# A change to a kernel

A Trainium2 kernel in raw Bass. Each change is traced through the code before it is run; then its result is given, and at the end why.

## The inputs

The reference program's inputs, by name, type and shape:

~~~text
x: float32 [64, 128, 256]
ctx_1024: float32 [64, 128, 256]
g_xattn: float32 [2]
g_ffn: float32 [2]
L0_xattn_W_qkv: float32 [256, 768]
L0_xattn_W_proj: float32 [256, 256]
L0_xattn_b_proj: float32 [256]
L0_ffn_router_w: float32 [8, 256]
L0_ffn_w1: float32 [8, 256, 1024]
L0_ffn_b1: float32 [8, 1024]
L0_ffn_w2: float32 [8, 1024, 256]
L0_ffn_b2: float32 [8, 256]
L1_xattn_wq: float32 [256, 256]
L1_xattn_wk: float32 [256, 256]
L1_xattn_wv: float32 [256, 256]
L1_xattn_wo: float32 [256, 256]
L1_ffn_gate_W: float32 [256, 4]
L1_ffn_gate_b: float32 [4]
L1_ffn_W1: float32 [4, 256, 256]
L1_ffn_b1: float32 [4, 256]
L1_ffn_g1: float32 [4, 256]
L1_ffn_be1: float32 [4, 256]
L1_ffn_W2: float32 [4, 256, 256]
L1_ffn_b2: float32 [4, 256]
L1_ffn_g2: float32 [4, 256]
L1_ffn_be2: float32 [4, 256]
~~~

## The kernel

This version passes the check below. Parts that the changes do not touch are left out, as marked.

~~~python
from contextlib import ExitStack
import concourse.bass as bass
from concourse import mybir
P = 128
ALU = mybir.AluOpType
ACT = mybir.ActivationFunctionType
AX_X = mybir.AxisListType.X
F32 = mybir.dt.float32
F32R = mybir.dt.float32r
BF16 = mybir.dt.bfloat16
I32 = mybir.dt.int32
U32 = mybir.dt.uint32
LN_EPS = 1e-5
class At:
    def __init__(self, pair, off, span=2):
        if isinstance(pair, int):
            pair, off = 0, span * pair + off
        self.pair, self.off, self.span = pair, off, span
    def __add__(self, n):
        return At(self.pair, self.off + n, self.span)
    def __sub__(self, n):
        return At(self.pair, self.off - n, self.span)
    @property
    def known(self):
        return isinstance(self.pair, int)
    @property
    def begun(self):
        return not self.known or self.off >= 0
    @property
    def at_edge(self):
        return self.known and self.off >= 0
    @property
    def parity(self):
        return self.off % 2
    def times(self, n, plus=0):
        return self.pair * (self.span * n) + (self.off * n + plus)
    def ring(self, count, n, plus=0):
        assert self.known or self.span % count == 0
        return self.pair * (self.span // count * n) + ((self.off // count) * n + plus)
    def within(self, count):
        return not self.known or 0 <= self.off < count
class Signal:
    def __init__(self, sem, per=1, base=0):
        self.sem, self.per, self.base = sem, per, base
    def after(self, batches):
        return Signal(self.sem, self.per, self.base + batches * self.per)
    def of(self, b):
        return self.sem
    def at(self, b, nth=None):
        return b.times(self.per, self.base + (self.per if nth is None else nth))
class Arrival:
    def __init__(self, sems, per=1, base=0):
        self.sems, self.per, self.base = sems, per, base
    def after(self, batches):
        return Arrival(self.sems, self.per, self.base + batches // len(self.sems) * 16 * self.per)
    def of(self, b):
        return self.sems[b.off % len(self.sems)]
    def at(self, b):
        return b.ring(len(self.sems), 16 * self.per, self.base + 16 * self.per)
# ... lines 60 to 73 left out
def flamingo_gated(nc, x, ctx_in, consts, gates, wq, wk, wv, wp, b_proj, router, w1_0, b1_0, w2_0, b2_0,
                   gate_w, gate_w_first, w1_1, w1_first_1, b2_1, g1_1, be1_1, w2_1, g2_1, be2_1, out):
    B, S, D = x.shape
    C = D // P
    H = 16
    DH = D // H
    N = B * S
    E0 = w1_0.shape[0]
    F0 = b1_0.shape[2] * P
    FC = F0 // P
    CAP = -(-3 * N // (2 * E0))
    G = 256
    GT = G // P
    BLOCKS = CAP // G
    NH = (N - E0) // G + E0
    OUT_BLOCKS = (E0 - 1) * BLOCKS + NH
    E1 = w1_1.shape[2]
    SOFT = float(DH) ** -0.5
    HP = 4
    FAR = float(1 << 20)
    assert S == P and C == 2 and DH == 16 and CAP % G == 0 and B % 8 == 0
    LEAD, TAIL, WARM, SPAN = 4, (13, 6), 16, 8
    CH = 4
    ATTENTION_WORDS = 18432
    QK_AT, PROB_AT = 7950, 12558
    PARTS = 4
    ZERO_PARTS = 12
    LAST_WEIGHTS, LAST_SPLIT = 2, 7
    F_AFTER = 67
    FIRST_WEIGHTS, FIRST_SPLIT, SPLIT_PARTS = 1, 5, 8
    assert E0 * CAP // P % ZERO_PARTS == 0
    es = ExitStack()
    with es:
        def sb(name, shape, dt=F32):
            return es.enter_context(nc.sbuf_tensor(name, shape, dt))
        def sem(name):
            return es.enter_context(nc.semaphore(name))
        def signal(name, per=1):
            return Signal(sem(name), per)
        def arrival(name, per=1, ring=2):
            return Arrival([sem(f"{name}_{n}") for n in range(ring)], per)
        x1_d = nc.dram_tensor("x1_d", (B, S, D), F32, kind="Internal").ap()
        x2_d = nc.dram_tensor("x2_d", (B, S, D), F32, kind="Internal").ap()
        x3_d = nc.dram_tensor("x3_d", (B, S, D), F32, kind="Internal").ap()
        slots_d = nc.dram_tensor("slots_d", (E0 * CAP, D), F32, kind="Internal").ap()
        eo_d = nc.dram_tensor("eo_d", (OUT_BLOCKS * G, D), F32, kind="Internal").ap()
        ps = es.enter_context(nc.psum_tensor("ps", [P, 8, 512], F32))
# ... lines 121 to 134 left out
        at = 288
# ... lines 136 to 163 left out
        def psb(name, shape, dt=F32):
            return phase.enter_context(nc.sbuf_tensor(name, shape, dt))
# ... lines 166 to 273 left out
        b2_hl = psb("b2_hl", [P, E1, D], F32R)
        ones2 = psb("ones2", [P, P], F32R)
# ... lines 276 to 278 left out
        be2_in = psb("be2_in", [P, D])
# ... lines 280 to 298 left out
        gw8_t = psb("gw8_t", [P, 2, P])
        h_st = psb("h_st", [P, E1, 6])
# ... lines 301 to 314 left out
        def signals(prefix, arrivals, counts):
            named = {name: arrival(prefix + name, per) for name, per in arrivals.items()}
            named.update({name: signal(prefix + name, per) for name, per in counts.items()})
            return named
# ... lines 319 to 329 left out
        y1 = {k: v if k in only_second else v.after(B) for k, v in attention.items()}
# ... lines 331 to 353 left out
        def pick(t, b):
            if b.known:
                return t[b.off]
            v = t[bass.ds(b.times(1), 1)]
            return v.rearrange("a p n -> p (a n)") if len(t.shape) == 3 else v.rearrange("a p t n -> p (a t) n")
        def token(t, b, n=1):
            return t[:, b.off:b.off + n] if b.known else t[:, bass.ds(b.times(1), n)]
        def chunk(b):
            assert b.off % CH == 0 and b.span % CH == 0
            return At(b.pair, b.off // CH, b.span // CH)
        def row(t, b):
            if b.known:
                return t[b.off]
            return t[bass.ds(b.times(1), 1)].rearrange("a p n -> p (a n)")
        block = es.enter_context(nc.Block())
        @block.sync
        def _(sp):
# ... lines 371 to 376 left out
            def expert_at(g):
                return sp.value_load(expert_of[0:1, g.off:g.off + 1], min_val=0, max_val=E0 - 1) if g.off else 0
            def block_at(g):
                return sp.value_load(block_of[0:1, g.off:g.off + 1], min_val=0, max_val=E0 * BLOCKS - 1) if g.off else 0
            def out_at(g):
                return sp.value_load(out_of[0:1, g.off:g.off + 1], min_val=0, max_val=OUT_BLOCKS - 1) if g.off else 0
            def weights(g):
                if (g - 2).begun:
                    sp.wait_ge(z["wh_done"].of(g - 2), z["wh_done"].at(g - 2))
                    sp.wait_ge(z["wl_done"].of(g - 2), z["wl_done"].at(g - 2))
                e = bass.ds(expert_at(g), 1)
                raw = w_raws[g.parity]
                sp.dma_start(raw[:, 0:C * F0], w1_0[e].rearrange("e p c f -> p (e c f)")).then_inc(z["w_came"].of(g), 16)
                sp.dma_start(raw[:, C * F0:2 * C * F0], w2_0[e].rearrange("e p c f -> p (e c f)")).then_inc(z["w_came"].of(g), 16)
                if (g - 3).begun:
                    sp.wait_ge(z["eo_done"].of(g - 3), z["eo_done"].at(g - 3))
                sp.dma_start(b1_in[:, g.off % 3, :], b1_0[e].rearrange("e p c -> p (e c)")).then_inc(z["w_came"].of(g), 16)
                sp.dma_start(b2_in[:, g.off % 3, :], b2_0[e].rearrange("e p c -> p (e c)")).then_inc(z["w_came"].of(g), 16)
            def layer1_weights():
                sp.wait_ge(s_padded, 3)
                for dst, src in ((w1f, w1_1), (w2f, w2_1), (gw_in, gate_w), (gw_first, gate_w_first), (w1_first, w1_first_1), (b2_raw, b2_1), (g1_in, g1_1),
                                 (be1_in, be1_1), (g2_in, g2_1), (be2_in, be2_1)):
                    sp.dma_start(dst[0:E1] if dst is be2_in else dst[:], src).then_inc(s_fw, 16)
            def attention_weights(n):
                for dst, src in ((w_q, wq), (w_k, wk), (w_vp, wv)):
                    sp.dma_start(dst[:], src[n]).then_inc(s_w[n], 16)
            def fstep(s):
                b = s + 4
                if b.within(B):
                    if (b - 8).begun:
                        sp.wait_ge(f["summed"].of(b - 8), f["summed"].at(b - 8))
                    if s.known and s.off < B + TAIL[1] - F_AFTER:
                        sp.wait_ge(y1["x1_stored"].of(b), y1["x1_stored"].at(b))
                    sp.dma_start(x3[:, b.off % 8, :], row(x3_d, b)).then_inc(f["x3_came"].of(b), 16)
                b = s - 4
                if b.within(B):
                    sp.wait_ge(f["mix"].of(b), f["mix"].at(b))
                    sp.dma_start(row(out, b), x4[:, b.parity, :]).then_inc(f["x4_stored"].of(b), 16)
            for n in range(2):
# ... lines 416 to 422 left out
                def step(s):
# ... lines 424 to 439 left out
                    if b.within(B):
                        sp.wait_ge(y["x1_done"].of(b), y["x1_done"].at(b))
                        sp.dma_start(row(dst_d, b), x1[:, b.off % 4, :]).then_inc(y["x1_stored"].of(b), 16)
                    if n == 0 and s.known and 0 <= s.off < ZERO_PARTS:
# ... lines 444 to 465 left out
                    def slots(g):
                        if (g - 3).begun:
                            sp.wait_ge(z["g_turned"].of(g - 3), z["g_turned"].at(g - 3))
                        sp.dma_start(xg[:, g.off % 3], slots_v[bass.ds(block_at(g), 1)].rearrange("g p t d -> p (g t) d"))\
                            .then_inc(z["xg_came"].of(g), 16)
# ... lines 471 to 491 left out
        def _(pool):
            def carrier():
                nc.gpsimd.tensor_tensor(pool_tick[:], neg_half[0:1], neg_half[0:1], ALU.mult)
# ... lines 495 to 499 left out
            def fstep(s):
                b = s - 2
                if b.within(B):
                    st = f["k_rstd"]
                    pool.wait_ge(f["k_stats"].of(b), f["k_stats"].at(b))
                    if (b - 1).begun:
                        pool.wait_ge(f["u_done"].of(b - 1), f["u_done"].at(b - 1))
                    nc.gpsimd.tensor_tensor(k_rs[:, 0, :], k_mv[:, :, 1], eps.to_broadcast([P, E1]), ALU.add).then_inc(st.sem, 1)
                    pool.wait_ge(st.of(b), st.at(b, 1))
                    nc.gpsimd.tensor_tensor(k_rs[:, 1, :], k_rs[:, 0, :], neg_half.to_broadcast([P, E1]), ALU.pow).then_inc(st.sem, 1)
                    pool.wait_ge(f["gwt_done"].of(b), f["gwt_done"].at(b))
                    pool.wait_ge(st.of(b), st.at(b, 2))
                    nc.gpsimd.tensor_tensor(k_rw[:], k_rs[:, 1, :], gw8[:, b.parity, 0:E1], ALU.mult).then_inc(st.sem, 1)
                b = s + 1
                if b.within(B):
                    st = f["rstd"]
                    pool.wait_ge(f["st"].of(b), f["st"].at(b))
                    if (b - 1).begun:
                        pool.wait_ge(f["xf_done"].of(b - 1), f["xf_done"].at(b - 1))
                    nc.gpsimd.tensor_tensor(frs[:, 0:1], fmv[:, 1:2], eps, ALU.add).then_inc(st.sem, 1)
                    pool.wait_ge(st.of(b), st.at(b, 1))
                    nc.gpsimd.tensor_tensor(frs[:, 1:2], frs[:, 0:1], neg_half, ALU.pow).then_inc(st.sem, 1)
                    pool.wait_ge(st.of(b), st.at(b, 2))
                    nc.gpsimd.tensor_tensor(frs[:, 2:3], fmv[:, 0:1], frs[:, 1:2], ALU.mult).then_inc(st.sem, 1)
                    pool.wait_ge(st.of(b), st.at(b, 3))
                    nc.gpsimd.tensor_tensor(frs[:, 3:4], frs[:, 2:3], neg_one, ALU.mult).then_inc(st.sem, 1)
                b = s - 1
                if b.within(B):
                    pool.wait_ge(f["gate_mix"].of(b), f["gate_mix"].at(b))
                    if (b - 2).begun:
                        pool.wait_ge(f["gw_turned"].of(b - 2), f["gw_turned"].at(b - 2))
                    nc.gpsimd.tensor_tensor(gw8[:, b.parity, 0:E1], gwa[:], gwb[:], ALU.add).then_inc(f["gwt_done"].sem, 1)
                b = s - 2
                if b.within(B):
                    pool.wait_ge(f["u_done"].of(b), f["u_done"].at(b))
                    if (b - 1).begun:
                        pool.wait_ge(f["summed"].of(b - 1), f["summed"].at(b - 1))
                    nc.gpsimd.tensor_tensor(u2s[:], u2g[:, 0:2, :], u2g[:, 2:4, :], ALU.add).then_inc(f["halved"].sem, 1)
                b = s
                if b.within(B):
                    st = f["h_rstd"]
                    pool.wait_ge(f["h_stats"].of(b), f["h_stats"].at(b))
                    if (b - 1).begun:
                        pool.wait_ge(f["z_act"].of(b - 1), f["z_act"].at(b - 1))
                    nc.gpsimd.tensor_tensor(h_rs[:, 0, :], h_mv[:, :, 1], eps.to_broadcast([P, E1]), ALU.add).then_inc(st.sem, 1)
                    pool.wait_ge(st.of(b), st.at(b, 1))
                    nc.gpsimd.tensor_tensor(h_rs[:, 1, :], h_rs[:, 0, :], neg_half.to_broadcast([P, E1]), ALU.pow).then_inc(st.sem, 1)
                b = s - 2
                if b.within(B):
                    pool.wait_ge(f["halved"].of(b), f["halved"].at(b))
                    nc.gpsimd.tensor_tensor(u2t[:], u2s[:, 0, :], u2s[:, 1, :], ALU.add).then_inc(f["summed"].sem, 1)
                    pool.wait_ge(f["summed"].of(b), f["summed"].at(b, 1))
                    nc.gpsimd.tensor_tensor(rest[:, b.parity, :], u2t[:], x3[:, b.off % 8, :], ALU.add).then_inc(f["summed"].sem, 1)
                b = s - 3
                if b.within(B):
                    pool.wait_ge(f["summed"].of(b), f["summed"].at(b))
                    pool.wait_ge(f["mixed_done"].of(b), f["mixed_done"].at(b))
                    if (b - 2).begun:
                        pool.wait_ge(f["x4_stored"].of(b - 2), f["x4_stored"].at(b - 2))
                    nc.gpsimd.tensor_tensor(x4[:, b.parity, :], rest[:, b.parity, :], mixed[:, b.parity, :], ALU.add).then_inc(f["mix"].sem, 1)
            for n in range(2):
                y = sy[n]
                def masked(dst, src):
                    return nc.gpsimd.tensor_tensor(dst, src.unsqueeze(2).to_broadcast([P, 2, 2, P]),
                                                   head_mask.unsqueeze(1).unsqueeze(3).to_broadcast([P, 2, 2, P]), ALU.mult)
                def rstd(stats, mv, rs, steps, b):
                    pool.wait_ge(stats.of(b), stats.at(b))
                    if (b - 1).begun:
                        pool.wait_ge(steps.of(b - 1), steps.at(b - 1))
                    nc.gpsimd.tensor_tensor(rs[:, 0:1], mv[:, 1:2], eps, ALU.add).then_inc(steps.sem, 1)
                    pool.wait_ge(steps.of(b), steps.at(b, 1))
                    nc.gpsimd.tensor_tensor(rs[:, 1:2], rs[:, 0:1], neg_half, ALU.pow).then_inc(steps.sem, 1)
                def step(s):
                    b = s + 1
                    if b.within(B):
                        if (b - 1).begun:
                            pool.wait_ge(y["xh_done"].of(b - 1), y["xh_done"].at(b - 1))
                        rstd(y["n1_stats"], mv1, rs1, y["n1_rstd"], b)
                    b = s - 5
                    if n == 0 and b.within(B):
                        if (b - 1).begun:
                            pool.wait_ge(y["xh2_done"].of(b - 1), y["xh2_done"].at(b - 1))
                        rstd(y["n2_stats"], mv2, rs2, y["n2_rstd"], b)
                    b = s + 3
                    if n == 1 and b.within(B):
                        if (b - 4).begun:
                            pool.wait_ge(y["x2_done"].of(b - 4), y["x2_done"].at(b - 4))
                        nc.gpsimd.tensor_copy(slot_in[:, b.off % 4, :], token(slot_all, b)).then_inc(y["slot_read"].sem, 1)
                        pool.wait_ge(y["slot_read"].of(b), y["slot_read"].at(b))
                        if not b.known:
                            carrier()
                        pool.indirect_dma_start(
                            out=y_in[:, b.off % 4, :], out_offset=None, in_=eo_d[0:E0 * CAP, :],
                            in_offset=bass.IndirectOffsetOnAxis(ap=slot_in[:, b.off % 4, 0:1], axis=0),
                            bounds_check=E0 * CAP - 1, oob_is_err=False).then_inc(y["y_came"].of(b), 16)
                    b = s - 1
                    if n == 0 and b.within(B):
                        pool.wait_ge(y["xh_done"].of(b), y["xh_done"].at(b))
                        if b.known and b.off == 0:
                            pool.wait_ge(s_bias, 1)
                        nc.gpsimd.tensor_tensor(x_in[:, b.off % 8, :], x_in[:, b.off % 8, :], bp_g[:], ALU.add)\
                            .then_inc(y["res_biased"].sem, 1)
                    b = s - 4
                    if b.within(B):
                        pool.wait_ge(y["o_t_done"].of(b), y["o_t_done"].at(b))
# ... lines 605 to 625 left out
                    if n == 0 and b.within(B):
# ... lines 627 to 632 left out
                        pool.indirect_dma_start(
                            out=slots_d, out_offset=bass.IndirectOffsetOnAxis(ap=slot_s[:, chunk(b - j).parity, j:j + 1], axis=0),
                            in_=xh2[:, b.off % 8, :], in_offset=None,
                            bounds_check=E0 * CAP - 1, oob_is_err=False).then_inc(y["scattered"].of(b), 16)
                    if n == 1 and s.known and s.off >= F_AFTER - 4:
                        fstep(At(0, s.off - F_AFTER))
# ... lines 639 to 646 left out
        def _(act):
# ... lines 648 to 652 left out
            def fstep(s):
                b = s + 1
                if b.within(B):
                    act.wait_ge(f["rstd"].of(b), f["rstd"].at(b))
                    if (b - 8).begun:
                        act.wait_ge(f["mixed_done"].of(b - 8), f["mixed_done"].at(b - 8))
                    nc.scalar.activation(xf[:, b.off % 8, 0:D], x3[:, b.off % 8, :], ACT.Identity, scale=frs[:, 1:2], bias=frs[:, 3:4])\
                        .then_inc(f["xf_done"].sem, 1)
                    act.wait_ge(f["x_turned"].of(b), f["x_turned"].at(b))
                    if (b - 2).begun:
                        act.wait_ge(f["gates_done"].of(b - 2), f["gates_done"].at(b - 2))
                    nc.scalar.activation(xft_hi[:, b.parity].rearrange("p c k -> p (c k)"), ps[:, 0, 0:D], ACT.Copy)\
                        .then_inc(f["x_hi_done"].sem, 1)
                b = s
                if b.within(B):
                    act.wait_ge(f["h_rstd"].of(b), f["h_rstd"].at(b))
                    if (b - 2).begun:
                        act.wait_ge(f["z_turned"].of(b - 2), f["z_turned"].at(b - 2))
                    for e in range(E1):
                        nc.scalar.activation(z1[:, b.parity, e, :], ps[:, 2 + e // 2, (e % 2) * D:(e % 2 + 1) * D], ACT.Copy,
                                             scale=h_rs[:, 1, e:e + 1]).then_inc(f["z_act"].sem, 1)
                    act.wait_ge(f["gate_steps"].of(b), f["gate_steps"].at(b))
                    if (b - 1).begun:
                        act.wait_ge(f["gate_mix"].of(b - 1), f["gate_mix"].at(b - 1))
                    nc.scalar.activation(gexp[:], gdiff[:], ACT.Exp).then_inc(f["gexp_done"].sem, 1)
                b = s - 2
                if b.within(B):
                    act.wait_ge(f["gw_turned"].of(b), f["gw_turned"].at(b))
                    if (b - 2).begun:
                        act.wait_ge(f["be_done"].of(b - 2), f["be_done"].at(b - 2))
                    nc.scalar.activation(gw8_t[0:E1, b.parity, :], ps[0:E1, 1, 0:P], ACT.Copy).then_inc(f["gw_t_done"].sem, 1)
                b = s
                if b.within(B):
                    if (b - 2).begun:
                        act.wait_ge(f["down1_done"].of(b - 2), f["down1_done"].at(b - 2))
                    for e in range(E1):
                        if e % 2 == 0:
                            act.wait_ge(f["z_turned"].of(b), f["z_turned"].at(b, e // 2 + 1))
                        for c in range(C):
                            nc.scalar.activation(a_t[:, b.parity, e, c, :], ps[:, 4 + e // 2, (e % 2 * 2 + c) * P:(e % 2 * 2 + c + 1) * P],
                                                 ACT.Relu, scale=g1_in[:, e, c:c + 1], bias=be1_in[:, e, c:c + 1])\
                                .then_inc(f["a_done"].sem, 1)
            for n in range(2):
# ... lines 696 to 698 left out
                def step(s):
# ... lines 700 to 767 left out
                    if n == 0 and s.known and FIRST_SPLIT <= s.off < FIRST_SPLIT + SPLIT_PARTS:
# ... lines 769 to 771 left out
                        nc.scalar.activation(w_hl[:, 0, 0, cols], w_raw0[:, cols], ACT.Copy)\
                            .then_inc(s_first_hi if k < SPLIT_PARTS - 1 else z["wh_done"].sem, 1 if k < SPLIT_PARTS - 1 else PARTS)
                    if n == 1 and s.off == LAST_SPLIT:
                        act.wait_ge(s_fw, 16 * 10)
                        nc.scalar.activation(be2_in[0:E1], be2_in[0:E1], ACT.Copy, scale=g_t[0:E1, 3:4]).then_inc(s_fset, 1)
                    if n == 1 and s.off == LAST_SPLIT + 12:
                        act.wait_ge(s_fset2, 8)
# ... lines 779 to 797 left out
                if n == 0:
                    def split_weights(g):
                        act.wait_ge(z["w_came"].of(g), z["w_came"].at(g))
                        if (g - 2).begun:
                            act.wait_ge(z["down_done"].of(g - 2), z["down_done"].at(g - 2))
                        for k in range(PARTS):
                            cols = slice(k * 4096 // PARTS, (k + 1) * 4096 // PARTS)
                            nc.scalar.activation(w_hl[:, g.parity, 0, cols], w_raws[g.parity][:, cols], ACT.Copy).then_inc(z["wh_done"].sem, 1)
                    def turned(g):
                        for c in range(C):
                            act.wait_ge(z["g_turned"].of(g), z["g_turned"].at(g, c + 1))
                            if c == 0:
                                if (g - 2).begun:
                                    act.wait_ge(z["up_done"].of(g - 2), z["up_done"].at(g - 2))
                            nc.scalar.activation(xgt_hi[:, g.parity, c, :], ps[:, 6 + c, 0:G], ACT.Copy)\
                                .then_inc(z["xg_hi_done"].sem, 1)
                    act.wait_ge(sy[0]["slots_steps"].of(last_chunk), sy[0]["slots_steps"].at(last_chunk))
                    turned(At(0, 0))
                    for n_g in range(NH):
# ... lines 817 to 819 left out
                        for fc in range(FC):
                            act.wait_ge(z["up_done"].of(g), z["up_done"].at(g, fc + 1))
                            if fc >= 4:
                                act.wait_ge(z["hid_lo_done"].of(g), z["hid_lo_done"].at(g, fc - 3))
                            elif (g - 1).begun:
                                act.wait_ge(z["hid_lo_done"].of(g - 1), z["hid_lo_done"].at(g - 1, FC - 3 + fc))
                            nc.scalar.activation(hid[:, fc % 4, :], ps[:, 2 + fc % 4, 0:G], ACT.Gelu,
                                                 bias=b1_in[:, g.off % 3, fc:fc + 1]).then_inc(z["hid_done"].sem, 1)
                            if fc % 2 == 1:
                                if fc == 1 and (g - 1).begun:
                                    act.wait_ge(z["down_done"].of(g - 1), z["down_done"].at(g - 1))
                                act.wait_ge(z["hid_done"].of(g), z["hid_done"].at(g, fc + 1))
                                nc.scalar.activation(hid_hi[:, fc, :], hid[:, fc % 4, :], ACT.Copy).then_inc(z["hid_hi_made"].sem, 1)
                        if (g + 1).within(NH):
                            turned(g + 1)
                            split_weights(g + 1)
            run_steps(act, B, 4, 4, 11, fstep, SPAN, start=B + TAIL[1] - F_AFTER)
        @block.tensor
        def _(pe):
            pe.wait_ge(s_cst, 48)
            pe.wait_ge(s_cst2, 4)
            pe.wait_ge(s_set, 3)
            def fstep(s):
                b = s
                if b.within(B):
                    pe.wait_ge(f["x_lo_done"].of(b), f["x_lo_done"].at(b))
                    if (b - 1).begun:
                        pe.wait_ge(f["z_act"].of(b - 1), f["z_act"].at(b - 1))
                    for half in range(2):
                        dst = ps[:, 2 + half, :]
                        two = slice(2 * half, 2 * half + 2)
                        for c in range(C):
                            for xt, w in ((xft_hi, w1_hi), (xft_hi, w1_lo), (xft_lo, w1_hi)):
                                mm = pe.matmul(dst, xt[:, b.parity, c, :], w[:, c, two, :].rearrange("p e n -> p (e n)"),
                                               start=(c == 0 and w is w1_hi and xt is xft_hi), stop=(c == C - 1 and xt is xft_lo))
                        mm.then_inc(f["up1_done"].sem, 1)
                b = s - 3
                if b.within(B):
                    pe.wait_ge(f["gw_t_done"].of(b), f["gw_t_done"].at(b))
                    if (b - 1).begun:
                        pe.wait_ge(f["mixed_done"].of(b - 1), f["mixed_done"].at(b - 1))
                    if (b + 2).within(B):
                        pe.wait_ge(f["gates_read"].of(b + 2), f["gates_read"].at(b + 2))
                    pe.matmul(ps[:, 1, 256:512], gw8_t[:, b.parity, :], be2_in[:], start=True, stop=True).then_inc(f["be_done"].sem, 1)
                b = s
                if b.within(B):
                    if (b - 1).begun:
                        pe.wait_ge(f["gates_read"].of(b - 1), f["gates_read"].at(b - 1))
                    if (b - 3).begun:
                        pe.wait_ge(f["gw_t_done"].of(b - 3), f["gw_t_done"].at(b - 3))
                    if (b - 4).begun:
                        pe.wait_ge(f["mixed_done"].of(b - 4), f["mixed_done"].at(b - 4))
                    for c in range(C):
                        pe.matmul(ps[:, 1, 128:128 + 2 * E1], xft_hi[:, b.parity, c, :], gw_hl[:, c].rearrange("p h e -> p (h e)"),
                                  start=(c == 0), stop=False, skip_group_check=True)
                        mm = pe.matmul(ps[:, 1, 128:128 + E1], xft_lo[:, b.parity, c, :], gw_hl[:, c, 0, :],
                                       start=False, stop=(c == C - 1), skip_group_check=True)
                    mm.then_inc(f["gates_done"].sem, 1)
                b = s + 1
                if b.within(B):
                    pe.wait_ge(f["xf_done"].of(b), f["xf_done"].at(b))
                    if (b - 1).begun:
                        pe.wait_ge(f["x_lo_done"].of(b - 1), f["x_lo_done"].at(b - 1))
                    for c in range(C):
                        mm = pe.transpose(ps[:, 0, c * P:(c + 1) * P], xf[:, b.off % 8, c * P + 1:(c + 1) * P + 1], ident)
                    mm.then_inc(f["x_turned"].sem, 1)
                b = s - 1
                if b.within(B):
                    if (b - 1).begun:
                        pe.wait_ge(f["u_done"].of(b - 1), f["u_done"].at(b - 1))
                    else:
                        pe.wait_ge(y1["x1_done"].of(At(0, B - 1)), y1["x1_done"].at(At(0, B - 1)))
                    for e in range(E1):
                        if e % 2 == 0:
                            pe.wait_ge(f["a_done"].of(b), f["a_done"].at(b, 4 * (e // 2) + 4))
                        dst = ps[:, 6 + e // 2, (e % 2) * D:(e % 2 + 1) * D]
                        if e % 2 == 0:
                            pe.matmul(ps[:, 6 + e // 2, :], ones2[:], b2_hl[:, e:e + 2, :].rearrange("p e n -> p (e n)"),
                                      start=True, stop=False, skip_group_check=True)
                        for c in range(C):
                            mm = pe.matmul(dst, a_t[:, b.parity, e, c, :], w2f[:, e, c, :], start=False, stop=True, skip_group_check=True)
                        if e % 2 == 1:
                            mm.then_inc(f["down1_done"].sem, 1)
                b = s - 2
                if b.within(B):
                    pe.wait_ge(f["k_rstd"].of(b), f["k_rstd"].at(b))
                    if (b + 2).within(B):
                        pe.wait_ge(f["gates_read"].of(b + 2), f["gates_read"].at(b + 2))
                    if (b - 1).begun:
                        pe.wait_ge(f["mixed_done"].of(b - 1), f["mixed_done"].at(b - 1))
                    pe.transpose(ps[0:E1, 1, 0:P], gw8[:, b.parity, :], ident).then_inc(f["gw_turned"].sem, 1)
                b = s
                if b.within(B):
                    if (b - 1).begun:
                        pe.wait_ge(f["a_done"].of(b - 1), f["a_done"].at(b - 1))
                    for e in range(E1):
                        if e % 2 == 0:
                            pe.wait_ge(f["z_act"].of(b), f["z_act"].at(b, e + 2))
                        for c in range(C):
                            mm = pe.transpose(ps[:, 4 + e // 2, (e % 2 * 2 + c) * P:(e % 2 * 2 + c + 1) * P],
                                              z1[:, b.parity, e, c * P:(c + 1) * P], ident)
                        if e % 2 == 1:
                            mm.then_inc(f["z_turned"].sem, 1)
            for n in range(2):
# ... lines 924 to 926 left out
                def scores_turned(b):
                    p = b.parity
                    for j in range(HP):
                        r0 = 32 * j
                        pe.matmul(scores[:, j, :], ones_r[r0:r0 + 32, :], nmax_x[r0:r0 + 32, p].rearrange("p a k -> p (a k)"),
                                  start=True, stop=False, skip_group_check=True)
                    pe.wait_ge(y["qm_done"].of(b), y["qm_done"].at(b))
                    for hf in range(2):
                        for j in range(HP):
                            r0 = 32 * j
                            mm = pe.matmul(scores[:, j, hf * 256:(hf + 1) * 256], qk[r0:r0 + 32, b.off % 4, 2 + hf, :],
                                           qm[r0:r0 + 32, p, hf, :, :].rearrange("p m k -> p (m k)"),
                                           start=False, stop=True, skip_group_check=True)
                    mm.then_inc(y["s2_done"].sem, 1)
                def max_scores(b):
# ... lines 942 to 955 left out
                def step(s):
# ... lines 957 to 967 left out
                    if b.within(B):
# ... lines 969 to 971 left out
                        if (b - 2).begun:
                            pe.wait_ge(y["x1_done"].of(b - 2), y["x1_done"].at(b - 2))
                        elif (b - 1).begun:
                            pe.wait_ge(y["o_pad_done"].of(b - 1), y["o_pad_done"].at(b - 1))
# ... lines 976 to 989 left out
                    def projections(w, part, src):
                        for m in range(C):
                            for c in range(C):
                                mm = pe.matmul(b5[:, (part + m) * P:(part + m + 1) * P], w[:, c, m * P:(m + 1) * P],
                                               src[:, c, :], start=(c == 0), stop=(c == C - 1))
                        return mm
# ... lines 996 to 1025 left out
                    if n == 0:
                        counts = (s - 10).off % CH == 0 and (s - 10).within(B)
                        routes = (s - 6).within(B)
                        if (counts or routes) and not (s - 3).within(B):
                            if (s - 5).within(B):
                                pe.wait_ge(y["x1_done"].of(s - 5), y["x1_done"].at(s - 5))
                            else:
                                pe.wait_ge(y["lg_read"].of(s - 7), y["lg_read"].at(s - 7))
# ... lines 1034 to 1059 left out
                    if b.within(B):
                        pe.wait_ge(y["o_lo_done"].of(b), y["o_lo_done"].at(b))
                        if not (b + 1).within(B):
                            pe.wait_ge(y["x1_done"].of(b - 1), y["x1_done"].at(b - 1))
                        if b.known and b.off == 0:
                            pe.wait_ge(s_wp[n], 3)
# ... lines 1066 to 1089 left out
                if n == 0:
                    pe.wait_ge(sy[0]["slots_steps"].of(last_chunk), sy[0]["slots_steps"].at(last_chunk))
                    def turn(g):
                        pe.wait_ge(z["xg_came"].of(g), z["xg_came"].at(g))
                        if (g - 1).begun:
                            pe.wait_ge(z["xg_lo_done"].of(g - 1), z["xg_lo_done"].at(g - 1))
                        for c in range(C):
                            for t in range(GT):
                                mm = pe.transpose(ps[:, 6 + c, t * P:(t + 1) * P], xg[:, g.off % 3, t, c * P:(c + 1) * P], ident)
                            mm.then_inc(z["g_turned"].sem, 1)
                    turn(At(0, 0))
                    for n_g in range(NH):
# ... lines 1102 to 1121 left out
                        for fc in range(FC):
                            pe.wait_ge(z["hid_lo_done"].of(g), z["hid_lo_done"].at(g, fc + 1))
                            at = C * F0 + fc * D
                            for i in range(GT):
# ... lines 1126 to 1128 left out
                                for ht, w in ((hid_hi, 0), (hid_hi, 1), (hid_lo, 0)):
                                    mm = pe.matmul(ps[:, q, i * D:(i + 1) * D], ht[:, fc, i * P:(i + 1) * P], w_hl[:, q, w, at:at + D],
                                                   start=(fc == 0 and i == 0 and k == 0), stop=(fc == FC - 1 and k == 2), skip_group_check=True)
                                    k += 1
                        mm.then_inc(z["down_done"].sem, 1)
            run_steps(pe, B, 4, 4, 11, fstep, SPAN, start=B + TAIL[1] - F_AFTER)
        @block.vector
        def _(dve):
            def carrier():
                dve.memset(dve_tick[:], 0.0)
# ... lines 1139 to 1146 left out
            dve.wait_ge(s_tanh, 1)
            def stats(banks, st, sig, done, b, half):
                dve.wait_ge(done.of(b), done.at(b, half + 1))
                for e in (2 * half, 2 * half + 1):
                    nc.vector.bn_stats(st[:, e, :], ps[:, banks + half, (e % 2) * D:(e % 2 + 1) * D]).then_inc(sig.sem, 1)
            def stats_in_all(st, mv, sig, b):
                dve.wait_ge(sig.of(b), sig.at(b, E1))
                if not b.known:
                    carrier()
                for e in range(E1):
                    nc.vector.bn_aggr(mv[:, e, :], st[:, e, :]).then_inc(sig.sem, 1)
            def fstep(s):
                b = s - 1
                if b.within(B):
                    gm = f["gate_mix"]
                    dve.wait_ge(f["gexp_done"].of(b), f["gexp_done"].at(b))
                    if (b - 1).begun:
                        dve.wait_ge(f["gwt_done"].of(b - 1), f["gwt_done"].at(b - 1))
                    nc.vector.tensor_scalar(gsum[:], gexp[:], 1.0, None, ALU.add).then_inc(gm.sem, 1)
                    dve.wait_ge(gm.of(b), gm.at(b, 1))
                    nc.vector.reciprocal(gw[:, 0:1], gsum[:]).then_inc(gm.sem, 1)
                    dve.wait_ge(gm.of(b), gm.at(b, 2))
                    nc.vector.tensor_scalar(gw[:, 1:2], gexp[:], gw[:, 0:1], None, ALU.mult).then_inc(gm.sem, 1)
                    nc.vector.tensor_scalar(gwa[:], iota_e[:, 0:E1], gidx[:, 0:1], gw[:, 0:1], ALU.is_equal, ALU.mult).then_inc(gm.sem, 1)
                    dve.wait_ge(gm.of(b), gm.at(b, 3))
                    nc.vector.tensor_scalar(gwb[:], iota_e[:, 0:E1], gidx[:, 1:2], gw[:, 1:2], ALU.is_equal, ALU.mult).then_inc(gm.sem, 1)
                b = s - 2
                if b.within(B):
                    dve.wait_ge(f["k_rstd"].of(b), f["k_rstd"].at(b))
                    if (b - 1).begun:
                        dve.wait_ge(f["halved"].of(b - 1), f["halved"].at(b - 1))
                    for e in range(E1):
                        nc.vector.scalar_tensor_tensor(out=u2g[:, e, :], in0=ps[:, 6 + e // 2, (e % 2) * D:(e % 2 + 1) * D],
                                                       scalar=k_rw[:, e:e + 1], in1=g2_in[:, e, :],
                                                       op0=ALU.mult, op1=ALU.mult).then_inc(f["u_done"].sem, 1)
                b = s
                if b.within(B):
                    stats(2, h_st, f["h_stats"], f["up1_done"], b, 0)
                    stats(2, h_st, f["h_stats"], f["up1_done"], b, 1)
                    stats_in_all(h_st, h_mv, f["h_stats"], b)
                    dve.wait_ge(f["gates_done"].of(b), f["gates_done"].at(b))
                    nc.vector.tensor_copy(gpart[:], ps[:, 1, 128 + E1:128 + 2 * E1]).then_inc(f["gates_half"].sem, 1)
                    dve.wait_ge(f["gates_half"].of(b), f["gates_half"].at(b))
                    nc.vector.tensor_tensor(gpad[:, b.parity, 0:E1], ps[:, 1, 128:128 + E1], gpart[:], ALU.add).then_inc(f["gates_read"].sem, 1)
                b = s - 3
                if b.within(B):
                    dve.wait_ge(f["be_done"].of(b), f["be_done"].at(b))
                    if (b - 2).begun:
                        dve.wait_ge(f["mix"].of(b - 2), f["mix"].at(b - 2))
                    nc.vector.scalar_tensor_tensor(out=mixed[:, b.parity, :], in0=xf[:, b.off % 8, 0:D], scalar=g_t[:, 3:4],
                                                   in1=ps[:, 1, 256:512], op0=ALU.mult, op1=ALU.add).then_inc(f["mixed_done"].sem, 1)
                b = s
                if b.within(B):
                    gs = f["gate_steps"]
                    dve.wait_ge(f["gates_read"].of(b), f["gates_read"].at(b))
                    if not b.known:
                        carrier()
                    nc.vector.max(gtop[:], gpad[:, b.parity, :]).then_inc(gs.sem, 1)
                    dve.wait_ge(gs.of(b), gs.at(b, 1))
                    if not b.known:
                        carrier()
                    nc.vector.max_index(gtopi[:], gtop[:], gpad[:, b.parity, :]).then_inc(gs.sem, 1)
# ... lines 1209 to 1214 left out
                if b.within(B):
                    dve.wait_ge(f["x_hi_done"].of(b), f["x_hi_done"].at(b))
                    nc.vector.tensor_tensor(xft_lo[:, b.parity].rearrange("p c k -> p (c k)"), ps[:, 0, 0:D],
                                            xft_hi[:, b.parity].rearrange("p c k -> p (c k)"), ALU.subtract).then_inc(f["x_lo_done"].sem, 1)
                b = s - 1
                if b.within(B):
                    stats(6, k_st, f["k_stats"], f["down1_done"], b, 0)
                b = s + 2
                if b.within(B):
# ... lines 1224 to 1235 left out
            for n in range(2):
# ... lines 1237 to 1239 left out
                def step(s):
                    b = s - 1
                    if b.within(B):
# ... lines 1243 to 1245 left out
                        nc.vector.tensor_reduce(nmax[:, b.parity, :, 0:4], scores.rearrange("p a (r k) -> p a r k", k=P),
                                                AX_X, ALU.max, negate=True).then_inc(y["max_done"].sem, 1)
                    b = s + 1
                    if b.within(B):
# ... lines 1250 to 1338 left out
                    if b.within(B):
# ... lines 1340 to 1344 left out
                        res = x_in if n == 0 else x2
                        nc.vector.tensor_tensor(x1[:, b.off % 4, :], b6[:, 0:D], res[:, b.off % 8, :], ALU.add).then_inc(y["x1_done"].sem, 1)
                    b = s + 3
                    if n == 1 and b.within(B):
# ... lines 1349 to 1353 left out
                    if n == 0 and b.within(B):
                        dve.wait_ge(y["x1_done"].of(b), y["x1_done"].at(b))
                        nc.vector.bn_stats(st2[:], x1[:, b.off % 4, :]).then_inc(y["n2_stats"].sem, 1)
                        dve.wait_ge(y["n2_stats"].of(b), y["n2_stats"].at(b, 1))
# ... lines 1358 to 1402 left out
                    if n == 1 and s.off == LAST_SPLIT + 5:
                        dve.wait_ge(s_fset2, 4)
                        nc.vector.tensor_scalar(w1_mean[:], w1_mean[:], 1.0 / D, None, ALU.mult).then_inc(s_fset2, 1)
                        nc.vector.tensor_tensor(gw_in[:], gw_in[:], gw_first[:], ALU.subtract).then_inc(s_fset2, 1)
                        nc.vector.tensor_scalar(ones2[0:2], ident[0:2, :], 0.0, 1.0, ALU.mult, ALU.add).then_inc(s_fset2, 1)
                    if n == 1 and s.off == LAST_SPLIT + 8:
                        dve.wait_ge(s_fset2, 5)
# ... lines 1410 to 1451 left out
                    if n == 1 and s.off == LAST_SPLIT + 35:
                        nc.vector.memset(gw8_t[:], 0.0).then_inc(s_fset2, 1)
                        dve.wait_ge(s_fset2, 23)
                        nc.vector.scalar_tensor_tensor(out=b2_hl[0:2].rearrange("p e n -> p (e n)"),
# ... lines 1456 to 1466 left out
                if n == 0:
# ... lines 1468 to 1489 left out
                    def split_weights(g):
                        if (g - 2).begun:
                            dve.wait_ge(z["down_done"].of(g - 2), z["down_done"].at(g - 2))
                        for k in range(PARTS):
                            cols = slice(k * 4096 // PARTS, (k + 1) * 4096 // PARTS)
                            dve.wait_ge(z["wh_done"].of(g), z["wh_done"].at(g, k + 1))
                            nc.vector.tensor_tensor(w_hl[:, g.parity, 1, cols], w_raws[g.parity][:, cols], w_hl[:, g.parity, 0, cols],
                                                    ALU.subtract).then_inc(z["wl_done"].sem, 1)
                    def turned(g):
                        for c in range(C):
                            dve.wait_ge(z["xg_hi_done"].of(g), z["xg_hi_done"].at(g, c + 1))
                            if c == 0:
                                if (g - 2).begun:
                                    dve.wait_ge(z["up_done"].of(g - 2), z["up_done"].at(g - 2))
                            nc.vector.tensor_tensor(xgt_lo[:, g.parity, c, :], ps[:, 6 + c, 0:G], xgt_hi[:, g.parity, c, :],
                                                    ALU.subtract).then_inc(z["xg_lo_done"].sem, 1)
                    turned(At(0, 0))
                    for n_g in range(NH):
# ... lines 1508 to 1525 left out
                        for i in range(GT):
                            nc.vector.tensor_tensor(eo[:, g.parity, i, :], ps[:, g.parity, i * D:(i + 1) * D], b2_in[:, g.off % 3, :], ALU.add)\
                                .then_inc(z["eo_done"].sem, 1)
                    nc.vector.memset(b2_hl[:].bitcast(F32), 0.0).then_inc(s_padded, 1)
                    nc.vector.memset(ones2[:].bitcast(F32), 0.0).then_inc(s_padded, 1)
                    nc.vector.memset(be2_in[:], 0.0).then_inc(s_padded, 1)
                    dve.wait_ge(s_padded, 3)
            run_steps(dve, B, 4, 4, 11, fstep, None, start=B + TAIL[1] - F_AFTER)
# ... lines 1534 to 1555 left out
def _lay_out(i):
    import numpy as np
    B = i["x"].shape[0]
    a = {k: np.asarray(v) for k, v in i.items()}
    def rows(w):
        return w.reshape(-1, 128, w.shape[-1]).transpose(1, 0, 2)
    def by_score_order(w):
        return w.reshape(2, 4, 2, 16, -1).transpose(1, 0, 2, 3, 4).reshape(w.shape)
    def rows_then(w, last):
        return np.concatenate([w[1:], last[None, :]])
    def first_rows(w):
        return np.concatenate([np.broadcast_to(w[0:1], (255, w.shape[1])), np.zeros((1, w.shape[1]), w.dtype)])
# ... lines 1568 to 1594 left out
def kernel(**inputs):
# ... lines 1596 to 1601 left out
    for name, a in _lay_out(inputs).items():
        arrays[f"in_{name}_dram"] = a
        args[name] = nc.dram_tensor(f"in_{name}_dram", a.shape, _mybir.dt.from_np(a.dtype), kind="ExternalInput").ap()
    shape = _np.asarray(inputs["x"]).shape
    out = nc.dram_tensor("out_0_dram", shape, _mybir.dt.float32, kind="ExternalOutput").ap()
# ... lines 1607 to 1610 left out
~~~

## The check

Each version is built for the chip and then run in the instruction-level simulator with its race detector on. The run must end, and the outputs must be finite and agree with the reference within bounds. A version can fail by a data race, a semaphore race, a deadlock, NaN or inf, wrong values, a read of memory that it has not written, or a refusal by the build. The simulator fills memory that was never written with NaN and refuses most reads of bytes that still belong to an earlier tile.

## Change 1, to the kernel above

~~~diff
--- before.py
+++ after.py
@@ -580,7 +580,7 @@
                         if (b - 1).begun:
                             pool.wait_ge(y["xh2_done"].of(b - 1), y["xh2_done"].at(b - 1))
                         rstd(y["n2_stats"], mv2, rs2, y["n2_rstd"], b)
-                    b = s + 3
+                    b = s + 4
                     if n == 1 and b.within(B):
                         if (b - 4).begun:
                             pool.wait_ge(y["x2_done"].of(b - 4), y["x2_done"].at(b - 4))
@@ -853,14 +853,6 @@
                                 mm = pe.matmul(dst, xt[:, b.parity, c, :], w[:, c, two, :].rearrange("p e n -> p (e n)"),
                                                start=(c == 0 and w is w1_hi and xt is xft_hi), stop=(c == C - 1 and xt is xft_lo))
                         mm.then_inc(f["up1_done"].sem, 1)
-                b = s - 3
-                if b.within(B):
-                    pe.wait_ge(f["gw_t_done"].of(b), f["gw_t_done"].at(b))
-                    if (b - 1).begun:
-                        pe.wait_ge(f["mixed_done"].of(b - 1), f["mixed_done"].at(b - 1))
-                    if (b + 2).within(B):
-                        pe.wait_ge(f["gates_read"].of(b + 2), f["gates_read"].at(b + 2))
-                    pe.matmul(ps[:, 1, 256:512], gw8_t[:, b.parity, :], be2_in[:], start=True, stop=True).then_inc(f["be_done"].sem, 1)
                 b = s
                 if b.within(B):
                     if (b - 1).begun:
@@ -875,6 +867,23 @@
                         mm = pe.matmul(ps[:, 1, 128:128 + E1], xft_lo[:, b.parity, c, :], gw_hl[:, c, 0, :],
                                        start=False, stop=(c == C - 1), skip_group_check=True)
                     mm.then_inc(f["gates_done"].sem, 1)
+                b = s - 1
+                if b.within(B):
+                    if not (b - 1).begun:
+                        pe.wait_ge(y1["x1_done"].of(At(0, B - 1)), y1["x1_done"].at(At(0, B - 1)))
+                    for e in (0, 2):
+                        if (b - 1).begun:
+                            pe.wait_ge(f["u_done"].of(b - 1), f["u_done"].at(b - 1, e + 2))
+                        pe.matmul(ps[:, 6 + e // 2, :], ones2[:], b2_hl[:, e:e + 2, :].rearrange("p e n -> p (e n)"),
+                                  start=True, stop=False, skip_group_check=True)
+                b = s - 3
+                if b.within(B):
+                    pe.wait_ge(f["gw_t_done"].of(b), f["gw_t_done"].at(b))
+                    if (b - 1).begun:
+                        pe.wait_ge(f["mixed_done"].of(b - 1), f["mixed_done"].at(b - 1))
+                    if (b + 2).within(B):
+                        pe.wait_ge(f["gates_read"].of(b + 2), f["gates_read"].at(b + 2))
+                    pe.matmul(ps[:, 1, 256:512], gw8_t[:, b.parity, :], be2_in[:], start=True, stop=True).then_inc(f["be_done"].sem, 1)
                 b = s + 1
                 if b.within(B):
                     pe.wait_ge(f["xf_done"].of(b), f["xf_done"].at(b))
@@ -885,17 +894,10 @@
                     mm.then_inc(f["x_turned"].sem, 1)
                 b = s - 1
                 if b.within(B):
-                    if (b - 1).begun:
-                        pe.wait_ge(f["u_done"].of(b - 1), f["u_done"].at(b - 1))
-                    else:
-                        pe.wait_ge(y1["x1_done"].of(At(0, B - 1)), y1["x1_done"].at(At(0, B - 1)))
                     for e in range(E1):
                         if e % 2 == 0:
                             pe.wait_ge(f["a_done"].of(b), f["a_done"].at(b, 4 * (e // 2) + 4))
                         dst = ps[:, 6 + e // 2, (e % 2) * D:(e % 2 + 1) * D]
-                        if e % 2 == 0:
-                            pe.matmul(ps[:, 6 + e // 2, :], ones2[:], b2_hl[:, e:e + 2, :].rearrange("p e n -> p (e n)"),
-                                      start=True, stop=False, skip_group_check=True)
                         for c in range(C):
                             mm = pe.matmul(dst, a_t[:, b.parity, e, c, :], w2f[:, e, c, :], start=False, stop=True, skip_group_check=True)
                         if e % 2 == 1:
@@ -1170,6 +1172,9 @@
                     nc.vector.tensor_scalar(gwa[:], iota_e[:, 0:E1], gidx[:, 0:1], gw[:, 0:1], ALU.is_equal, ALU.mult).then_inc(gm.sem, 1)
                     dve.wait_ge(gm.of(b), gm.at(b, 3))
                     nc.vector.tensor_scalar(gwb[:], iota_e[:, 0:E1], gidx[:, 1:2], gw[:, 1:2], ALU.is_equal, ALU.mult).then_inc(gm.sem, 1)
+                b = s
+                if b.within(B):
+                    stats(2, h_st, f["h_stats"], f["up1_done"], b, 0)
                 b = s - 2
                 if b.within(B):
                     dve.wait_ge(f["k_rstd"].of(b), f["k_rstd"].at(b))
@@ -1181,7 +1186,6 @@
                                                        op0=ALU.mult, op1=ALU.mult).then_inc(f["u_done"].sem, 1)
                 b = s
                 if b.within(B):
-                    stats(2, h_st, f["h_stats"], f["up1_done"], b, 0)
                     stats(2, h_st, f["h_stats"], f["up1_done"], b, 1)
                     stats_in_all(h_st, h_mv, f["h_stats"], b)
                     dve.wait_ge(f["gates_done"].of(b), f["gates_done"].at(b))
~~~

### Trace

1. The diff, hunk by hunk.
 - Pool, n == 1: the gather into `y_in[:, b.off % 4]` moves from `b = s + 3` to `b = s + 4`. It touches `slot_in`, `slot_read`, `y_came`, and the guard `x2_done(b - 4)`.
 - PE `fstep`: the `be` matmul (bank 1, columns 256:512, `be_done`) leaves its place before the gates matmuls.
 - PE `fstep`: after the gates matmuls (bank 1, columns from 128) come two seed matmuls into banks 6 and 7, with waits on `u_done` counts 2 and 4 or on `x1_done(B-1)`. The `be` matmul follows with its old waits.
 - PE `fstep`: the down section loses its `u_done`/`x1_done` waits and its seeds.
 - DVE `fstep`: `stats(..., b, 0)` of bank 2 moves ahead of the `u2g` reads of banks 6 and 7.

2. Gather, slots. At s=-4 b=0, at s=-3 b=1, at s=0 b=4. For b=4 the wait is `x2_done(0)`, which DVE makes in its `b = s + 3` stage, so at its step -3. No cycle arises. Slot 0 of `y_in` and of `slot_in` is free once x2 of batch 0 exists. LEAD is 4; the loop bounds of `run_steps` and Pool's call are left out, so coverage of b=0 and of the last looped trip cannot be read.

3. Gather, semaphore. Is the number in flight changed? In step s, `rstd(y["n1_stats"], ..., s + 1)` precedes the gather. If n1_stats follows x2, as the names suggest, the old gather s+3 had only s+2 beside it, while the new gather s+4 has s+2 and s+3. With a ring of 2 semaphores, s+2 and s+4 would share one, and the Trainium skill's DMA page warns that two DMAs in flight on one semaphore can fill each other's count. With a ring of 4, `x2_done(b - 4)` orders the sharers. The lines that make `y_came` are left out. The default in `arrival` is 2, but `x3_came` is printed with a depth that 2 would not carry in the tail, so rings can be overridden. This stays open and carries no verdict.

4. Seeds, WAR on banks 6 and 7. DVE issues `u2g` for e=0..3, each incrementing `u_done`. Count 2 of batch b-1 means e=0,1, the readers of bank 6, have completed; count 4 means bank 7 is read too. While PE seeds bank 6, DVE may read bank 7, a different bank. The k statistics of b-1 read both banks before `k_rstd(b-1)`, which `u2g` waits for. Closed by `f["u_done"].at(b - 1, e + 2)`.

5. Seeds, accumulation. Seed e=0 has `start=True` over bank 6, and the down matmuls follow with `start=False`. Between them come `be` (bank 1) and the x transposes (bank 0). Neither clears bits in banks 6 or 7, since a clear covers one bank only. Operands `ones2` and `b2_hl` are the same tensors, read in the same `fstep` trip. Values hold.

6. Seeds, deadlock at the first trip. In fstep(1), b=0, PE waits for `x1_done(B-1)` before transposing x of batch 2. Could x1 of B-1 depend on that transpose? Its DVE instruction lies in `step`, outside `fstep`. DVE fstep(1) also waits for `down1_done(0)`, which in the passing code came after the same PE wait. Had x1 of B-1 followed DVE fstep(1), the earlier order would already have closed a cycle. ACT fstep(1) waits for `z_turned(1)`, also behind that wait, and Pool fstep(1) waits for `h_stats(1)` from DVE. No cycle.

7. Deadlock at a middle trip, s=10. PE: up1(10), gates(10), seed(9) waits `u_done(8)`. DVE fstep(10): gate_mix(9) needs `gexp_done(9)` from ACT fstep(9); half 0 of h statistics needs `up1_done(10,1)`, already issued; u(8) needs `k_rstd(8)`, first in Pool fstep(10), whose k statistics come from DVE fstep(9). All reachable. ACT then waits `x_turned(11)`, which PE issues after the seed and `be(7)`. `be(7)` needs `gw_t_done(7)` (ACT fstep 9), `mixed_done(6)` (DVE fstep 9) and `gates_read(9)` (DVE fstep 9). No cycle.

8. DVE hunk. `h_st` entries 0,1 of batch 10 are rewritten after `up1_done(10)`. PE issued up1(10) after `z_act(9)`, which follows `h_rstd(9)` and the whole of `h_stats(9)`, so the aggregates of 9 are done. The semaphore's increment order is unchanged. Bank 2 is read while PE is at bank 3. This closes.

9. The moved `be`. Before, at s=10 PE ran be(7), then gates(10). The wait `if (b + 2).within(B): pe.wait_ge(f["gates_read"].of(b + 2), ...)` names batch 9, the latest gates whose reader could be in bank 1. Now gates(10) is issued first and ends with `mm.then_inc(f["gates_done"].sem, 1)`. Does anything hold be(7) until DVE has read gates(10)?

10. DVE fstep(10), after u(8) and the h statistics, waits `gates_done(10)` and reads `ps[:, 1, 128 + E1:128 + 2 * E1]` into `gpart`, then `ps[:, 1, 128:128 + E1]` into `gpad`, which increments `gates_read` for batch 10. PE before be(7) waits for `u_done(8)` through the seeds, `gw_t_done(7)`, `mixed_done(6)` and `gates_read(9)`. Each of these is reached before DVE's reads of gates(10); none implies `gates_read(10)`.

11. In the other direction, DVE first waits for be(7) at `f["be_done"].of(b)` in its mixed stage, after both gates reads. So the PE write of `ps[:, 1, 256:512]` and two DVE reads of bank 1 are unordered both ways. Columns are disjoint, but bank and all four quadrants coincide. The Trainium skill's PSUM page says a TensorE write and a VectorE read in one bank and quadrant collide even at disjoint columns, and asks for guarding by bank.

12. Is the guard really by bank in this kernel? The gw8 transpose into `ps[0:E1, 1, 0:P]` at b = s-2 waits for `gates_read(b + 2)`, that is s=10, although its columns miss the gates. That block stands after gates(s) and names the right batch; `be`, now also after gates(s), still names s-1. First such trip is s=3: be(0) waits `gates_read(2)` while gates(3) is being read. It repeats until s=B-1. For s=B no new gates exist.

13. Other bank 1 pairs: gates(s) still waits `mixed_done(s-4)` and `gw_t_done(s-3)`; the transpose still waits `mixed_done(s-3)`. The be values themselves are unaffected by the exchange.

14. Weighing: the bank 1 pair is met from fstep(3) onwards and is unordered on every schedule, though actual overlap depends on timing because DVE has statistics to do first. The `y_came` ring would be met earlier but rests on unseen lines. The forecast is a data race in PSUM bank 1 between the moved `be` matmul and the gates reads.

Verdict before the run: it fails with a data race (chance of passing: 14 in 100).

### Result

The version failed with a data race.

~~~text
PsumBankConflict: PSUM bank conflict (core 0): DVE READ(ps) and the earlier PE WRITE(ps) both use PSUM bank 1, partitions 0-31, and nothing orders them: the earlier instruction is PE instruction #12676 and engine DVE is only synchronized with PE instructions through #12673.
Prior Instruction I-30688 :  PE Matmult wait:S[f_gates_read]>=3 out=[dt.float32@ps_set+768:[[4096, 128], [1, 256]]] in=[dt.float32@be2_in_set:[[256, 128], [1, 256]], dt.float32@gw8_t_set:[[256, 128], [1, 128]]] start_tensor_calc=True stop_tensor_calc=True tile_size=(128, 128) tile_position=(0, 0)  update:S[f_be_done]++1
Current Instruction I-38806 : DVE TensorCopy wait:S[f_gates_done]>=4 out=[dt.float32@gpart_set:[[4, 128], [1, 4]]] in=[dt.float32@ps_set+644:[[4096, 128], [1, 4]]]  update:S[f_gates_half]++1
~~~

## Trying a fix

Steps 9 to 12 found it: I-30688 is `be(0)`, waiting `f_gates_read` >= 3 (batches 0 to 2); I-38806 reads gates(3), `f_gates_done` >= 4. DVE is synchronized through PE #12673, before `be` at #12676. `be` must wait for batch `b + 3`; its new place can stay.

~~~diff
--- before.py
+++ after.py
@@ -882,6 +882,6 @@
                     if (b - 1).begun:
                         pe.wait_ge(f["mixed_done"].of(b - 1), f["mixed_done"].at(b - 1))
-                    if (b + 2).within(B):
-                        pe.wait_ge(f["gates_read"].of(b + 2), f["gates_read"].at(b + 2))
+                    if (b + 3).within(B):
+                        pe.wait_ge(f["gates_read"].of(b + 3), f["gates_read"].at(b + 3))
                     pe.matmul(ps[:, 1, 256:512], gw8_t[:, b.parity, :], be2_in[:], start=True, stop=True).then_inc(f["be_done"].sem, 1)
                 b = s + 1
~~~

At trip s the wait now names batch s, so both DVE reads precede `be(s - 3)`. DVE reaches `gates_read(s)` before its own wait for `be_done(s - 3)`, and the statistics and `u2g` before it need no later PE work, so no cycle is seen. At s = B the previous trip's wait already covers batch B - 1. The remaining risk is the gather's `y_came` ring, whose lines are left out; that keeps the forecast short of certain. Chance of passing: 85 in 100.

The patched version passed the check.

The pass confirms the `b + 3` guard; no chip run was made. It cures the fault and keeps every hunk. It gives up the overlap of `be` and the x transposes behind it with the h statistics that DVE does before the gates reads. A DVE wait for `be_done` of batch s-3 ahead of the `gpart` copy would be another place; that was not run. The pass shows no `y_came` fault, though its lines stay unseen.

## Why change 1 failed

The case is decided by the rule on the Trainium skill's PSUM page: guard by bank and quadrant, not by address. Before the change, `be` stood ahead of the gates matmuls in PE's queue. Matmuls complete in program order, so DVE's wait for `gates_done` covered `be` as well.

A chip is exposed too: the page reports `PSUM_COLLISION` and wrong read data when such accesses overlap. Whether they overlap in this kernel is not run.

The trace in hindsight. The forecast was right, by the right cause; steps 9 to 12 decided it. Step 3's doubt about the `y_came` ring and step 2's about loop coverage rest on left-out lines; the patched version keeps `b = s + 4` and passes, so neither makes this check fail. Step 3's remark on the depth of `x3_came`, and step 2's placing of x2 in DVE's `b = s + 3` stage, are guesses at unseen lines. The patched version also keeps the early seeds and the moved bank 2 statistics that steps 4 to 8 closed.

To carry over. When a PE write is moved past another group of matmuls in the same PSUM bank, recheck which batch its read guard names: where the write and the reader of the newest group now issued before it share a quadrant, they must be ordered, for example by that guard or by a wait of the reader for the write, even when the columns are disjoint.
